# First version: two-layer graph network with the adjacency packed to bits in SBUF, run on hand-placed semaphores across all five engines, with a guarded fallback for non-0/1 input

A Trainium2 kernel in raw Bass, reviewed for correctness before it was run.

## The reference

~~~python
import numpy as np
import jax
import jax.numpy as jnp
def _softmax(x, axis=-1):
    return jax.nn.softmax(x, axis=axis)
def _gelu(x):
    return jax.nn.gelu(x, approximate=True)
def _silu(x):
    return jax.nn.silu(x)
def _sigmoid(x):
    return jax.nn.sigmoid(x)
def _layernorm(x, axis=-1, eps=1e-05):
    m = jnp.mean(x, axis=axis, keepdims=True)
    v = jnp.var(x, axis=axis, keepdims=True)
    return (x - m) / jnp.sqrt(v + eps)
def _scatter_add(tgt, idx, src, axis=0):
    return tgt.at[idx].add(src)
def _segment_sum(src, seg, n):
    return jax.ops.segment_sum(src, seg, n)
kernel_name = 'mk_adj_resnorm_d2_adj_r2_68d674'
def setup_inputs(seed: int=0):
    np.random.seed(seed)
    _w = jnp.asarray
    def _rec_inputs():
        import jax
        import jax.numpy as jnp
        _gk = jax.random.key(seed)
        x = -0.000929 + 1 * jax.random.normal(jax.random.fold_in(_gk, 1), (8192, 64), jnp.float32)
        _a = jax.random.bernoulli(jax.random.fold_in(_gk, 2), 0.000488281, (8192, 8192))
        _a = jnp.logical_or(_a, jnp.swapaxes(_a, -1, -2))
        _a = jnp.logical_or(_a, jnp.eye(8192, dtype=bool))
        _af = _a.astype(jnp.float32)
        adj = _af
        return (x, adj)
    x, adj = _rec_inputs()
    def _L0_gnn_setup():
        import jax, jax.numpy as jnp
        import numpy as np
        N = 8192
        D_IN = 64
        D_OUT = 64
        EDGE_P = 0.002
        key = jax.random.key(seed)
        kx, ka, kw = jax.random.split(key, 3)
        X = jax.random.normal(kx, (N, D_IN), dtype=jnp.float32)
        adj = (jax.random.uniform(ka, (N, N)) < EDGE_P).astype(jnp.float32)
        W = jax.random.normal(kw, (D_OUT, 2 * D_IN), dtype=jnp.float32) * (1.0 / np.sqrt(2 * D_IN))
        return {'X': X, 'adj': adj, 'W': W}
    _L0_gnn_all = _L0_gnn_setup()
    _L0_gnn_in = {k: v for k, v in _L0_gnn_all.items() if k in ('W',)}
    del _L0_gnn_all
    def _L1_gnn_setup():
        import jax, jax.numpy as jnp
        import numpy as np
        N = 8192
        IN_C = 64
        OUT_C = 64
        key = jax.random.key(seed)
        k1, k2, k3 = jax.random.split(key, 3)
        x = jax.random.normal(k1, (N, IN_C), dtype=jnp.float32)
        adj = jax.random.uniform(k2, (N, N), dtype=jnp.float32)
        scale = jnp.sqrt(6.0 / (IN_C + OUT_C))
        weight = jax.random.uniform(k3, (IN_C, OUT_C), dtype=jnp.float32, minval=-scale, maxval=scale)
        return {'x': x, 'adj': adj, 'weight': weight}
    _L1_gnn_all = _L1_gnn_setup()
    _L1_gnn_in = {k: v for k, v in _L1_gnn_all.items() if k in ('weight',)}
    del _L1_gnn_all
    return {'x': x, 'adj': adj, 'L0_gnn_W': _L0_gnn_in['W'], 'L1_gnn_weight': _L1_gnn_in['weight']}
def reference(x, adj, L0_gnn_W, L1_gnn_weight):
    import jax
    import jax.numpy as jnp
    def _L0_gnn_ref(X, adj, W):
        import jax, jax.numpy as jnp
        import numpy as np
        N = 8192
        D_IN = 64
        D_OUT = 64
        EDGE_P = 0.002
        deg = jnp.sum(adj, axis=1, keepdims=True)
        nb_agg = adj @ X / jnp.maximum(deg, 1.0)
        X_cat = jnp.concatenate([X, nb_agg], axis=1)
        out = X_cat @ W.T
        return jax.nn.relu(out)
    def _L1_gnn_ref(x, adj, weight):
        import jax, jax.numpy as jnp
        import numpy as np
        N = 8192
        IN_C = 64
        OUT_C = 64
        agg = adj @ x
        return agg @ weight
    x = _layernorm(x + _L0_gnn_ref(x, adj, L0_gnn_W), axis=-1)
    x = _layernorm(x + _L1_gnn_ref(x, adj, L1_gnn_weight), axis=-1)
    return x
_drawn_inputs = setup_inputs
def setup_inputs(seed=0):
    import zlib
    import numpy as np
    out = dict(_drawn_inputs(seed))
    spreads = {}
    factors = {}
    for name, (base, spread) in spreads.items():
        noise = np.random.default_rng([zlib.crc32(name.encode()), seed]).standard_normal(out[name].shape)
        drawn = base * np.exp(spread * noise) if base else spread * noise
        out[name] = jnp.asarray(drawn.astype(out[name].dtype))
    for name, factor in factors.items():
        out[name] = (out[name] * factor).astype(out[name].dtype)
    return out
~~~

## The kernel

A first version; none has passed the check yet.

The kernel reads the 8192×8192 adjacency from HBM once. It packs each 128×128 block into 16-bit words with a matmul against powers of two, and spreads the bits back into fp8 values of 2.0 as the stationary operand of the aggregation. Features are split into three bf16 parts to keep fp32 accuracy, and the factor 2 cancels in the degree division and in a layer norm with 4·eps. Layer-1 features that are already finished join the first pass, so the second pass covers only the remaining blocks. A check that every entry is 0 or 1 selects a slow exact path when it fails.

~~~python
from contextlib import ExitStack
import numpy as np
import concourse.bass as bass
from concourse import mybir
P = 128
N = 8192
D = 64
NB = N // P
NPAIR = NB // 2
EPS = 1e-5
HALF = N // 2
HB = NB // 2
SLOTS = 4
BITS = 16
WPB = P // BITS
UPB = WPB // 2
SHIFTS = 8
TWO_FP8 = 6
TWO_MASK = 0x40404040
GROUPS = 4
PPG = NPAIR // GROUPS
SPG = NB // GROUPS
LAG = 4
KNOWN = [max(0, SPG * g - LAG) for g in range(GROUPS)]
XW = 3 * D + 1
ZW = 3 * D
XZ = XW + ZW + 1
GCH = 512
GQ = GCH // P
GN = N // GCH
def pack_weights():
    w = np.zeros((P, WPB), np.float32)
    for i in range(P):
        w[i, (i % BITS) // 2] = 2.0 ** (8 * (i % 2) + i // BITS)
    return w
def gnn_kernel(nc, x, adj, w0, w1, packw_in, ident_in, out):
    fp32, bf16, u8 = mybir.dt.float32, mybir.dt.bfloat16, mybir.dt.uint8
    u16, u32, i32, fp8 = mybir.dt.uint16, mybir.dt.uint32, mybir.dt.int32, mybir.dt.float8e4
    ALU = mybir.AluOpType
    ACT = mybir.ActivationFunctionType
    AX = mybir.AxisListType.X
    ds = bass.ds
    ctx = ExitStack()
    with ctx:
        def sb(name, shape, dt):
            return ctx.enter_context(nc.sbuf_tensor(name, shape, dt))
        def pb(name, shape, dt):
            return ctx.enter_context(nc.psum_tensor(name, shape, dt))
        def sem(name):
            return ctx.enter_context(nc.semaphore(name))
        raw = [sb(f"raw{c}", [P, HALF], fp32) for c in range(SLOTS)]
        words = [sb(f"words{g}", [P, SPG, (NB - KNOWN[g]) * WPB], u16) for g in range(GROUPS)]
        words_now = sb("words_now", [P, 2, NB * WPB], u16)
        spread = sb("spread", [P, 2, NB, SHIFTS, UPB], u32)
        xz = sb("xz", [P, NB, XZ], bf16)
        resid = sb("resid", [P, NB, D], fp32)
        verdict = sb("verdict", [P, HALF], u8)
        bad = sb("bad", [P, 2 * NB], fp32)
        bad_row = sb("bad_row", [P, 1], fp32)
        flag = sb("flag", [1, 1], i32)
        ident = sb("ident", [P, P], fp32)
        packw_f = sb("packw_f", [P, WPB], fp32)
        packw = sb("packw", [P, WPB], bf16)
        ones = sb("ones", [P, 1], fp32)
        eps1 = sb("eps1", [P, 1], fp32)
        eps4 = sb("eps4", [P, 1], fp32)
        w0_sb = sb("w0_sb", [D, 2 * D], fp32)
        w0T = sb("w0T", [2 * D, D], fp32)
        w1_sb = sb("w1_sb", [D, D], fp32)
        agg = sb("agg", [P, 2, D], fp32)
        part = sb("part", [P, 2, D], fp32)
        part_kept = sb("part_kept", [P, 2, D], fp32)
        deg = sb("deg", [P, 2], fp32)
        deg_inv = sb("deg_inv", [P, 2], fp32)
        cat = sb("cat", [P, 2, 2 * D], fp32)
        catT = sb("catT", [2 * D, 2 * P], fp32)
        h = sb("h", [P, 2, D], fp32)
        stats = sb("stats", [P, 2, 6], fp32)
        meanvar = sb("meanvar", [P, 2, 2], fp32)
        std = sb("std", [P, 2], fp32)
        rstd = sb("rstd", [P, 2], fp32)
        x1 = sb("x1", [P, 2, D], fp32)
        x1_twice = sb("x1_twice", [P, 2, D], fp32)
        x1T = sb("x1T", [D, 2 * P], fp32)
        z_rest = sb("z_rest", [P, 2, D], fp32)
        ps_words = [pb(f"ps_words{i}", [P, 512], fp32) for i in range(2)]
        ps_agg = [pb(f"ps_agg{i}", [P, 512], fp32) for i in range(2)]
        ps_catT = pb("ps_catT", [P, 512], fp32)
        ps_lin0 = pb("ps_lin0", [P, 512], fp32)
        ps_x1T = pb("ps_x1T", [P, 512], fp32)
        ps_z = pb("ps_z", [P, 512], fp32)
        ps_lin0_v = ps_lin0[:, 0:2 * D].rearrange("p (a f) -> p a f", a=2)
        ps_z_v = ps_z[:, 0:2 * D].rearrange("p (a f) -> p a f", a=2)
        QX = NB // 2
        x_rest = [words[1 + q][:, :, :].rearrange("p a b -> p (a b)")[:, 0:QX * D * 2].bitcast(fp32)
                  .rearrange("p (j f) -> p j f", f=D) for q in range(2)]
        raw_in = [sem(f"raw_in{c}") for c in range(SLOTS)]
        x_in = sem("x_in")
        const_in = sem("const_in")
        out_written = sem("out_written")
        consts_made = sem("consts_made")
        w0_transposed = sem("w0_transposed")
        w0T_copied = sem("w0T_copied")
        x_hi_stored = sem("x_hi_stored")
        x_rest_made = sem("x_rest_made")
        x_mid_stored = sem("x_mid_stored")
        x_split = sem("x_split")
        half_packed = sem("half_packed")
        half_checked = sem("half_checked")
        words_copied = sem("words_copied")
        spread_done = sem("spread_done")
        product_done = sem("product_done")
        agg_read = sem("agg_read")
        deg_inverted = sem("deg_inverted")
        cat_written = sem("cat_written")
        cat_transposed = sem("cat_transposed")
        catT_copied = sem("catT_copied")
        lin0_done = sem("lin0_done")
        h_written = sem("h_written")
        stats_written = sem("stats_written")
        var_ready = sem("var_ready")
        std_ready = sem("std_ready")
        rstd_ready = sem("rstd_ready")
        normed = sem("normed")
        x1_doubled = sem("x1_doubled")
        resid_written = sem("resid_written")
        x1_transposed = sem("x1_transposed")
        x1T_copied = sem("x1T_copied")
        z_done = sem("z_done")
        z_hi_stored = sem("z_hi_stored")
        z_rest_made = sem("z_rest_made")
        z_mid_stored = sem("z_mid_stored")
        z_stored = sem("z_stored")
        bad_counted = sem("bad_counted")
        bad_summed = sem("bad_summed")
        flag_ready = sem("flag_ready")
        g_x_in = sem("g_x_in")
        g_chunk_in = sem("g_chunk_in")
        g_chunk_free = sem("g_chunk_free")
        g_row_summed = sem("g_row_summed")
        g_transposed = sem("g_transposed")
        g_copied = sem("g_copied")
        g_partial = sem("g_partial")
        g_added = sem("g_added")
        g_dve = sem("g_dve")
        g_rows_ready = sem("g_rows_ready")
        g_pe = sem("g_pe")
        g_act = sem("g_act")
        g_out = sem("g_out")
        block = ctx.enter_context(nc.Block())
        x_rows = x.rearrange("(j p) f -> p j f", p=P)
        out_rows = out.rearrange("(j p) f -> p j f", p=P)
        adj_stripes = adj.rearrange("(i p) n -> p i n", p=P)
        def apart(eng):
            eng.wait_ge(consts_made, 3)
        g_x = raw[0][:, 0:NB * D].rearrange("p (j f) -> p j f", f=D)
        g_x1 = raw[1][:, 0:NB * D].rearrange("p (j f) -> p j f", f=D)
        g_z = raw[2][:, 0:NB * D].rearrange("p (j f) -> p j f", f=D)
        g_chunk = raw[3][:, 0:GCH]
        g_chunkT = raw[3][:, GCH:2 * GCH]
        g_acc = agg[:, 0, :]
        g_rowsum = deg_inv[:, 1:2]
        @block.sync
        def _(sp):
            def load_half(t, c):
                stripe, half = 2 * t + c // 2, c % 2
                sp.dma_start(raw[c][:, :], adj_stripes[:, ds(stripe, 1), half * HALF:(half + 1) * HALF]
                             .rearrange("p a n -> p (a n)")).then_inc(raw_in[c], 16)
            sp.dma_start(packw_f[:, :], packw_in).then_inc(const_in, 16)
            load_half(0, 0)
            load_half(0, 1)
            sp.dma_start(resid[:, :, :], x_rows).then_inc(x_in, 16)
            sp.dma_start(ident[:, :], ident_in).then_inc(const_in, 16)
            sp.dma_start(w0_sb[:, :], w0).then_inc(const_in, 16)
            sp.dma_start(w1_sb[:, :], w1).then_inc(const_in, 16)
            load_half(0, 2)
            load_half(0, 3)
            with sp.Fori(1, NPAIR) as t:
                for c in range(SLOTS):
                    sp.wait_ge(half_packed, SLOTS * t + (c + 1 - SLOTS))
                    sp.wait_ge(half_checked, SLOTS * t + (c + 1 - SLOTS))
                    load_half(t, c)
            def store_pair(v):
                sp.dma_start(out_rows[:, ds(2 * v, 2), :], x1[:, :, :]).then_inc(out_written, 16)
            with sp.Fori(0, NPAIR) as v:
                sp.wait_ge(normed, v + (NPAIR + 1))
                store_pair(v)
            sp.wait_ge(out_written, 16 * NPAIR)
            sp.wait_ge(flag_ready, 1)
            taken = sp.value_load(flag[0:1, 0:1], min_val=0, max_val=1)
            with sp.If(taken != 0):
                sp.dma_start(g_x, x_rows).then_inc(g_x_in, 16)
                for layer in range(2):
                    with sp.Fori(0, NB) as i:
                        with sp.Fori(0, GN) as c:
                            n = i * GN + c + layer * NB * GN
                            sp.wait_ge(g_chunk_free, n + 1)
                            sp.wait_ge(g_row_summed, n + 1)
                            sp.dma_start(g_chunk, adj_stripes[:, ds(i, 1), ds(c * GCH, GCH)]
                                         .rearrange("p a n -> p (a n)")).then_inc(g_chunk_in, 16)
                        if layer == 1:
                            sp.wait_ge(g_rows_ready, i + 1)
                            sp.dma_start(out_rows[:, ds(i, 1), :].rearrange("p a f -> p (a f)"), x1[:, 0, :])\
                              .then_inc(g_out, 16)
                sp.wait_ge(g_out, 16 * NB)
        @block.tensor
        def _(pe):
            raw_hi = [r[:, :].bitcast(bf16) for r in raw]
            blocks = [spread[:, s, :, :, :].rearrange("p j s c -> p (j s c)").bitcast(fp8) for s in range(2)]
            def pack(t, s):
                if not isinstance(t, int) or t > 0:
                    pe.wait_ge(words_copied, 2 * t + (s - 1))
                for half in range(2):
                    c = 2 * s + half
                    pe.wait_ge(raw_in[c], 16 * t + 16)
                    for b in range(HB):
                        j = half * HB + b
                        last = nc.tensor.matmul(ps_words[s][:, j * WPB:(j + 1) * WPB],
                                                raw_hi[c][:, 2 * P * b + 1:2 * P * (b + 1):2], packw[:, :],
                                                start=True, stop=True)
                    last.then_inc(half_packed, 1)
            def product(t, s, known):
                pe.wait_ge(spread_done, 2 * t + (s + 1))
                if not isinstance(t, int) or t > 0:
                    pe.wait_ge(agg_read, 2 * t + (s - 1))
                apart(pe)
                for j in range(NB):
                    w = XW + ZW if j < known else XW
                    last = nc.tensor.matmul(ps_agg[s][:, 0:w], blocks[s][:, j * P:(j + 1) * P], xz[:, j, 0:w],
                                            start=(j == 0), stop=(j == NB - 1))
                last.then_inc(product_done, 1)
            def product2(t, s, known, lo, hi):
                if lo == known:
                    pe.wait_ge(spread_done, 2 * t + (s + 1 + NB))
                    pe.wait_ge(agg_read, 2 * t + (s - 1 + NB))
                apart(pe)
                for j in range(lo, hi):
                    last = nc.tensor.matmul(ps_agg[s][:, 0:ZW], blocks[s][:, j * P:(j + 1) * P],
                                            xz[:, j, XW:XW + ZW], start=(j == known), stop=(j == NB - 1))
                if hi == NB:
                    last.then_inc(product_done, 1)
            def transpose_cat(w):
                pe.wait_ge(cat_written, w + 1)
                if not isinstance(w, int) or w > 0:
                    pe.wait_ge(catT_copied, w)
                for s in range(2):
                    last = nc.tensor.transpose(ps_catT[:, s * P:(s + 1) * P], cat[:, s, :], ident[:, :])
                last.then_inc(cat_transposed, 1)
            def linear0(w):
                pe.wait_ge(catT_copied, w + 1)
                if not isinstance(w, int) or w > 0:
                    pe.wait_ge(h_written, w)
                for s in range(2):
                    last = nc.tensor.matmul(ps_lin0[:, s * D:(s + 1) * D], catT[:, s * P:(s + 1) * P], w0T[:, :],
                                            start=True, stop=True)
                last.then_inc(lin0_done, 1)
            def transpose_x1(w):
                pe.wait_ge(normed, w + 1)
                if not isinstance(w, int) or w > 0:
                    pe.wait_ge(x1T_copied, w)
                apart(pe)
                for s in range(2):
                    last = nc.tensor.transpose(ps_x1T[0:D, s * P:(s + 1) * P], x1[:, s, :], ident[:, :])
                last.then_inc(x1_transposed, 1)
            def linear1(w):
                pe.wait_ge(x1T_copied, w + 1)
                if not isinstance(w, int) or w > 0:
                    pe.wait_ge(z_rest_made, w)
                for s in range(2):
                    last = nc.tensor.matmul(ps_z[:, s * D:(s + 1) * D], x1T[:, s * P:(s + 1) * P], w1_sb[:, :],
                                            start=True, stop=True)
                last.then_inc(z_done, 1)
            def pair_body(v, known):
                transpose_x1(v - 2)
                pack(v, 1)
                linear1(v - 2)
                product(v, 0, known)
                transpose_cat(v - 1)
                pack(v + 1, 0)
                linear0(v - 1)
                product(v, 1, known)
            pe.wait_ge(consts_made, 3)
            pack(0, 0)
            pack(0, 1)
            pe.wait_ge(const_in, 16 * 4)
            nc.tensor.transpose(ps_x1T[:, 0:D], w0_sb[:, :], ident[0:D, 0:D]).then_inc(w0_transposed, 1)
            pe.wait_ge(w0T_copied, 1)
            pe.wait_ge(x_split, 2)
            product(0, 0, 0)
            pack(1, 0)
            product(0, 1, 0)
            pack(1, 1)
            product(1, 0, 0)
            transpose_cat(0)
            pack(2, 0)
            linear0(0)
            product(1, 1, 0)
            for g in range(GROUPS):
                if g > 0:
                    pe.wait_ge(z_stored, KNOWN[g] // 2)
                with pe.Fori(max(2, g * PPG), min((g + 1) * PPG, NPAIR - 1)) as v:
                    pair_body(v, KNOWN[g])
            v, known = NPAIR - 1, KNOWN[GROUPS - 1]
            transpose_x1(v - 2)
            pack(v, 1)
            linear1(v - 2)
            product(v, 0, known)
            transpose_cat(v - 1)
            linear0(v - 1)
            product(v, 1, known)
            transpose_x1(v - 1)
            linear1(v - 1)
            product2(0, 0, 0, 0, NB // 2)
            transpose_cat(v)
            linear0(v)
            product2(0, 0, 0, NB // 2, NB - LAG)
            transpose_x1(v)
            linear1(v)
            pe.wait_ge(z_stored, NPAIR)
            product2(0, 0, 0, NB - LAG, NB)
            product2(0, 1, 0, 0, NB)
            pe.wait_ge(bad_counted, 1)
            nc.tensor.matmul(ps_lin0[0:1, 0:1], bad_row[:, :], ones[:, :], start=True, stop=True)\
              .then_inc(bad_summed, 1)
            for g in range(GROUPS):
                with pe.Fori(max(1, g * PPG), (g + 1) * PPG) as v:
                    for s in range(2):
                        product2(v, s, KNOWN[g], KNOWN[g], NB)
            pe.wait_ge(flag_ready, 1)
            taken = pe.value_load(flag[0:1, 0:1], min_val=0, max_val=1)
            with pe.If(taken != 0):
                pe.wait_ge(out_written, 16 * NPAIR)
                pe.wait_ge(g_x_in, 16)
                pe.sem_inc(g_chunk_free, 1)
                for layer, source in enumerate((g_x, g_z)):
                    with pe.Fori(0, NB) as i:
                        with pe.Fori(0, GN) as c:
                            n = i * GN + c + layer * NB * GN
                            pe.wait_ge(g_chunk_in, 16 * n + 16)
                            pe.wait_ge(g_added, n + 1)
                            for q in range(GQ):
                                last = nc.tensor.transpose(ps_words[0][:, q * P:(q + 1) * P],
                                                           g_chunk[:, q * P:(q + 1) * P], ident[:, :])
                            last.then_inc(g_chunk_free, 1)
                            pe.wait_ge(g_copied, n + 1)
                            for q in range(GQ):
                                last = nc.tensor.matmul(ps_agg[0][:, 0:D], g_chunkT[:, q * P:(q + 1) * P],
                                                        source[:, ds(c * GQ + q, 1), :].rearrange("p a f -> p (a f)"),
                                                        start=(q == 0), stop=(q == GQ - 1))
                            last.then_inc(g_partial, 1)
                        if layer == 0:
                            pe.wait_ge(g_dve, 3 * i + 2)
                            nc.tensor.transpose(ps_catT[:, 0:P], cat[:, 0, :], ident[:, :]).then_inc(g_pe, 1)
                            pe.wait_ge(g_act, 4 * i + 1)
                            nc.tensor.matmul(ps_lin0[:, 0:D], catT[:, 0:P], w0T[:, :], start=True, stop=True)\
                              .then_inc(g_pe, 1)
                            pe.wait_ge(g_dve, 3 * i + 4)
                            nc.tensor.transpose(ps_x1T[0:D, 0:P], x1[:, 0, :], ident[:, :]).then_inc(g_pe, 1)
                            pe.wait_ge(g_act, 4 * i + 3)
                            nc.tensor.matmul(ps_z[:, 0:D], x1T[:, 0:P], w1_sb[:, :], start=True, stop=True)\
                              .then_inc(g_pe, 1)
                    if layer == 0:
                        pe.wait_ge(g_rows_ready, 1)
        @block.scalar
        def _(act):
            def copy_words(t, s, g):
                stripe_in_group = 2 * t + (s - SPG * g)
                act.wait_ge(half_packed, 4 * t + (2 * s + 2))
                if not isinstance(t, int) or t > 0:
                    act.wait_ge(spread_done, 2 * t + (s - 1))
                nc.scalar.activation(words_now[:, s, :], ps_words[s][:, :], ACT.Copy)
                nc.scalar.activation(words[g][:, ds(stripe_in_group, 1), :].rearrange("p a b -> p (a b)"),
                                     ps_words[s][:, KNOWN[g] * WPB:NB * WPB], ACT.Copy).then_inc(words_copied, 1)
            def copy_catT(w):
                act.wait_ge(cat_transposed, w + 1)
                if not isinstance(w, int) or w > 0:
                    act.wait_ge(lin0_done, w)
                nc.scalar.activation(catT[:, :], ps_catT[:, 0:2 * P], ACT.Copy).then_inc(catT_copied, 1)
            def copy_x1T(w):
                act.wait_ge(x1_transposed, w + 1)
                if not isinstance(w, int) or w > 0:
                    act.wait_ge(z_done, w)
                nc.scalar.activation(x1T[:, :], ps_x1T[0:D, 0:2 * P], ACT.Copy).then_inc(x1T_copied, 1)
            def standard_deviation(n, eps):
                act.wait_ge(var_ready, n + 1)
                if not isinstance(n, int) or n > 0:
                    act.wait_ge(rstd_ready, n)
                nc.scalar.activation(std[:, :], meanvar[:, :, 1], ACT.Sqrt, bias=eps[:, :]).then_inc(std_ready, 1)
            def store_z_hi(w):
                act.wait_ge(z_done, w + 1)
                nc.scalar.activation(xz[:, ds(2 * w, 2), XW:XW + D], ps_z_v, ACT.Copy).then_inc(z_hi_stored, 1)
            def pair_body(u, g):
                copy_catT(u - 2)
                copy_words(u, 0, g)
                standard_deviation(u - 2, eps1)
                copy_x1T(u - 2)
                copy_words(u, 1, g)
                store_z_hi(u - 2)
            act.wait_ge(consts_made, 3)
            copy_words(0, 0, 0)
            act.wait_ge(x_in, 16)
            for q in range(2):
                nc.scalar.activation(xz[:, q * QX:(q + 1) * QX, 0:D], resid[:, q * QX:(q + 1) * QX, :], ACT.Copy)\
                  .then_inc(x_hi_stored, 1)
            for q in range(2):
                act.wait_ge(x_rest_made, q + 1)
                nc.scalar.activation(xz[:, q * QX:(q + 1) * QX, D:2 * D], x_rest[q], ACT.Copy)\
                  .then_inc(x_mid_stored, 1)
            copy_words(0, 1, 0)
            act.wait_ge(w0_transposed, 1)
            nc.scalar.activation(w0T[:, :], ps_x1T[:, 0:D], ACT.Copy).then_inc(w0T_copied, 1)
            copy_words(1, 0, 0)
            copy_words(1, 1, 0)
            for g in range(GROUPS):
                with act.Fori(max(2, g * PPG), (g + 1) * PPG) as u:
                    pair_body(u, g)
            w = NPAIR - 2
            copy_catT(w)
            standard_deviation(w, eps1)
            copy_x1T(w)
            store_z_hi(w)
            copy_catT(w + 1)
            standard_deviation(w + 1, eps1)
            copy_x1T(w + 1)
            store_z_hi(w + 1)
            with act.Fori(0, NPAIR) as v:
                standard_deviation(v + NPAIR, eps4)
            act.wait_ge(flag_ready, 1)
            taken = act.value_load(flag[0:1, 0:1], min_val=0, max_val=1)
            with act.If(taken != 0):
                act.wait_ge(out_written, 16 * NPAIR)
                for layer in range(2):
                    with act.Fori(0, NB) as i:
                        with act.Fori(0, GN) as c:
                            n = i * GN + c + layer * NB * GN
                            act.wait_ge(g_chunk_free, n + 2)
                            nc.scalar.activation(g_chunkT, ps_words[0][:, :], ACT.Copy).then_inc(g_copied, 1)
                        if layer == 0:
                            act.wait_ge(g_pe, 4 * i + 1)
                            nc.scalar.activation(catT[:, 0:P], ps_catT[:, 0:P], ACT.Copy).then_inc(g_act, 1)
                            act.wait_ge(g_dve, 3 * i + 3)
                            nc.scalar.activation(std[:, 0:1], meanvar[:, 0, 1:2], ACT.Sqrt, bias=eps1[:, :])\
                              .then_inc(g_act, 1)
                            act.wait_ge(g_pe, 4 * i + 3)
                            nc.scalar.activation(x1T[:, 0:P], ps_x1T[0:D, 0:P], ACT.Copy).then_inc(g_act, 1)
                            act.wait_ge(g_pe, 4 * i + 4)
                            nc.scalar.activation(g_z[:, ds(i, 1), :].rearrange("p a f -> p (a f)"), ps_z[:, 0:D],
                                                 ACT.Copy).then_inc(g_act, 1)
                        else:
                            act.wait_ge(g_dve, i + (3 * NB + 2))
                            nc.scalar.activation(std[:, 0:1], meanvar[:, 0, 1:2], ACT.Sqrt, bias=eps1[:, :])\
                              .then_inc(g_act, 1)
        @block.vector
        def _(dve):
            now_lanes = [words_now[:, s, :].bitcast(u32).rearrange("p (j c) -> p j c", c=UPB) for s in range(2)]
            def check(t, s, half):
                c = 2 * s + half
                dve.wait_ge(raw_in[c], 16 * t + 16)
                nc.vector.scalar_tensor_tensor(verdict[:, :], raw[c][:, :], 0.0, raw[c][:, :], ALU.is_gt, ALU.not_equal,
                                               accum_out=bad[:, ds(4 * t + c, 1)]).then_inc(half_checked, 1)
            def spread_bits(s, lanes, first):
                for k in range(SHIFTS):
                    op = ALU.logical_shift_left if k <= TWO_FP8 else ALU.logical_shift_right
                    last = nc.vector.tensor_scalar(spread[:, s, first:NB, k, :], lanes, abs(TWO_FP8 - k), TWO_MASK,
                                                   op, ALU.bitwise_and)
                last.then_inc(spread_done, 1)
            def spread_now(t, s):
                dve.wait_ge(words_copied, 2 * t + (s + 1))
                if not isinstance(t, int) or t > 0:
                    dve.wait_ge(product_done, 2 * t + (s - 1))
                spread_bits(s, now_lanes[s], 0)
            def spread_kept(v, s, g):
                dve.wait_ge(product_done, 2 * v + (s - 1 + NB))
                kept = words[g][:, ds(2 * v + (s - SPG * g), 1), :].rearrange("p a b -> p (a b)")\
                    .bitcast(u32).rearrange("p (j c) -> p j c", c=UPB)
                spread_bits(s, kept, KNOWN[g])
            def read_sums(w, s, with_z):
                dve.wait_ge(product_done, 2 * w + (s + 1))
                if s == 0 and (not isinstance(w, int) or w > 0):
                    dve.wait_ge(cat_written, w)
                nc.vector.tensor_reduce(agg[:, s, :], ps_agg[s][:, 0:3 * D].rearrange("p (k f) -> p f k", k=3),
                                        axis=AX, op=ALU.add)
                if with_z:
                    nc.vector.tensor_reduce(part[:, s, :], ps_agg[s][:, XW:XW + ZW].rearrange("p (k f) -> p f k", k=3),
                                            axis=AX, op=ALU.add)
                nc.vector.tensor_scalar(deg[:, s:s + 1], ps_agg[s][:, 3 * D:3 * D + 1], 2.0, None, ALU.max)\
                  .then_inc(agg_read, 1)
            def invert_degree(w):
                dve.wait_ge(agg_read, 2 * w + 2)
                nc.vector.reciprocal(deg_inv[:, :], deg[:, :]).then_inc(deg_inverted, 1)
            def moments(n):
                dve.wait_ge(h_written, n + 1)
                for s in range(2):
                    last = nc.vector.bn_stats(stats[:, s, :], h[:, s, :])
                last.then_inc(stats_written, 1)
                dve.wait_ge(stats_written, n + 1)
                apart(dve)
                for s in range(2):
                    last = nc.vector.bn_aggr(meanvar[:, s, :], stats[:, s, :])
                last.then_inc(var_ready, 1)
            def residual1(w):
                dve.wait_ge(lin0_done, w + 1)
                if not isinstance(w, int) or w > 0:
                    dve.wait_ge(normed, w)
                nc.vector.scalar_tensor_tensor(h[:, :, :], ps_lin0_v, 0.0, resid[:, ds(2 * w, 2), :], ALU.max, ALU.add)\
                  .then_inc(h_written, 1)
                moments(w)
            def invert_std(n):
                dve.wait_ge(std_ready, n + 1)
                nc.vector.reciprocal(rstd[:, :], std[:, :]).then_inc(rstd_ready, 1)
            def z_minus_hi(w):
                dve.wait_ge(z_hi_stored, w + 1)
                if not isinstance(w, int) or w > 0:
                    dve.wait_ge(z_stored, w)
                nc.vector.tensor_tensor(z_rest[:, :, :], ps_z_v, xz[:, ds(2 * w, 2), XW:XW + D], ALU.subtract)\
                  .then_inc(z_rest_made, 1)
            def pair_body(u, with_z):
                for half in range(2):
                    check(u, 0, half)
                residual1(u - 2)
                spread_now(u, 0)
                invert_std(u - 2)
                read_sums(u - 1, 0, with_z)
                for half in range(2):
                    check(u, 1, half)
                z_minus_hi(u - 2)
                spread_now(u, 1)
                read_sums(u - 1, 1, with_z)
                invert_degree(u - 1)
            dve.wait_ge(const_in, 16 * 1)
            nc.vector.memset(ones[:, :], 1.0)
            nc.vector.memset(eps1[:, :], EPS).then_inc(consts_made, 1)
            nc.vector.memset(eps4[:, :], 4 * EPS).then_inc(consts_made, 1)
            nc.vector.memset(xz[:, :, 3 * D:3 * D + 1], 1.0)
            dve.wait_ge(const_in, 16 * 4)
            nc.vector.tensor_copy(packw[:, :], packw_f[:, :]).then_inc(consts_made, 1)
            for half in range(2):
                check(0, 0, half)
            spread_now(0, 0)
            for q in range(2):
                dve.wait_ge(x_hi_stored, q + 1)
                nc.vector.tensor_tensor(x_rest[q], resid[:, q * QX:(q + 1) * QX, :], xz[:, q * QX:(q + 1) * QX, 0:D],
                                        ALU.subtract).then_inc(x_rest_made, 1)
            for q in range(2):
                dve.wait_ge(x_mid_stored, q + 1)
                nc.vector.tensor_tensor(xz[:, q * QX:(q + 1) * QX, 2 * D:3 * D], x_rest[q],
                                        xz[:, q * QX:(q + 1) * QX, D:2 * D], ALU.subtract).then_inc(x_split, 1)
            for half in range(2):
                check(0, 1, half)
            spread_now(0, 1)
            for half in range(2):
                check(1, 0, half)
            spread_now(1, 0)
            read_sums(0, 0, False)
            for half in range(2):
                check(1, 1, half)
            spread_now(1, 1)
            read_sums(0, 1, False)
            invert_degree(0)
            with dve.Fori(2, PPG + 1) as u:
                pair_body(u, False)
            with dve.Fori(PPG + 1, NPAIR) as u:
                pair_body(u, True)
            w = NPAIR - 2
            dve.wait_ge(half_checked, 4 * NPAIR)
            nc.vector.tensor_reduce(bad_row[:, :], bad[:, :], axis=AX, op=ALU.add).then_inc(bad_counted, 1)
            residual1(w)
            spread_kept(0, 0, 0)
            invert_std(w)
            read_sums(w + 1, 0, True)
            spread_kept(0, 1, 0)
            z_minus_hi(w)
            read_sums(w + 1, 1, True)
            invert_degree(w + 1)
            residual1(w + 1)
            invert_std(w + 1)
            z_minus_hi(w + 1)
            def read_sums2(v, s):
                dve.wait_ge(product_done, 2 * v + (s + 1 + NB))
                nc.vector.tensor_reduce(agg[:, s, :], ps_agg[s][:, 0:ZW].rearrange("p (k f) -> p f k", k=3),
                                        axis=AX, op=ALU.add).then_inc(agg_read, 1)
            def residual2(v):
                dve.wait_ge(agg_read, 2 * v + (2 + NB))
                dve.wait_ge(normed, v + NPAIR)
                nc.vector.tensor_tensor(h[:, :, :], agg[:, :, :], resid[:, ds(2 * v, 2), :], ALU.add)\
                  .then_inc(h_written, 1)
                moments(v + NPAIR)
            def pair_body2(v, g):
                spread_kept(v, 0, g)
                read_sums2(v - 1, 0)
                spread_kept(v, 1, g)
                read_sums2(v - 1, 1)
                residual2(v - 1)
                invert_std(v - 1 + NPAIR)
            dve.wait_ge(resid_written, NPAIR)
            for g in range(GROUPS):
                with dve.Fori(max(1, g * PPG), (g + 1) * PPG) as v:
                    pair_body2(v, g)
            read_sums2(NPAIR - 1, 0)
            read_sums2(NPAIR - 1, 1)
            dve.wait_ge(bad_summed, 1)
            nc.vector.tensor_scalar(flag[:, :], ps_lin0[0:1, 0:1], 0.0, None, ALU.is_gt).then_inc(flag_ready, 1)
            residual2(NPAIR - 1)
            invert_std(2 * NPAIR - 1)
            dve.wait_ge(flag_ready, 1)
            taken = dve.value_load(flag[0:1, 0:1], min_val=0, max_val=1)
            with dve.If(taken != 0):
                dve.wait_ge(out_written, 16 * NPAIR)
                dve.wait_ge(g_x_in, 16)
                dve.sem_inc(g_row_summed, 1)
                dve.sem_inc(g_added, 1)
                nc.vector.memset(deg_inv[:, :], 0.0).then_inc(g_dve, 1)
                def g_normalise(rows, m):
                    nc.vector.bn_stats(stats[:, 0, :], h[:, 0, :]).then_inc(stats_written, 1)
                    dve.drain()
                    nc.vector.bn_aggr(meanvar[:, 0, :], stats[:, 0, :]).then_inc(g_dve, 1)
                    dve.wait_ge(g_act, m)
                    nc.vector.reciprocal(rstd[:, 0:1], std[:, 0:1])
                    dve.drain()
                    return nc.vector.tensor_scalar(rows, h[:, 0, :], meanvar[:, 0, 0:1], rstd[:, 0:1],
                                                   ALU.subtract, ALU.mult)
                for layer in range(2):
                    with dve.Fori(0, NB) as i:
                        nc.vector.memset(g_acc, 0.0)
                        nc.vector.memset(deg[:, 0:1], 0.0)
                        dve.drain()
                        with dve.Fori(0, GN) as c:
                            n = i * GN + c + layer * NB * GN
                            dve.wait_ge(g_chunk_in, 16 * n + 16)
                            nc.vector.tensor_reduce(g_rowsum, g_chunk, axis=AX, op=ALU.add).then_inc(g_row_summed, 1)
                            dve.drain()
                            nc.vector.tensor_tensor(deg[:, 0:1], deg[:, 0:1], g_rowsum, ALU.add)
                            dve.wait_ge(g_partial, n + 1)
                            nc.vector.tensor_tensor(g_acc, g_acc, ps_agg[0][:, 0:D], ALU.add).then_inc(g_added, 1)
                            dve.drain()
                        if layer == 0:
                            nc.vector.tensor_scalar(deg[:, 1:2], deg[:, 0:1], 1.0, None, ALU.max)
                            dve.drain()
                            nc.vector.reciprocal(deg_inv[:, 0:1], deg[:, 1:2])
                            nc.vector.tensor_copy(cat[:, 0, 0:D], g_x[:, ds(i, 1), :].rearrange("p a f -> p (a f)"))
                            dve.drain()
                            nc.vector.tensor_scalar(cat[:, 0, D:2 * D], g_acc, deg_inv[:, 0:1], None, ALU.mult)\
                              .then_inc(g_dve, 1)
                            dve.wait_ge(g_pe, 4 * i + 2)
                            nc.vector.scalar_tensor_tensor(h[:, 0, :], ps_lin0[:, 0:D], 0.0,
                                                           g_x[:, ds(i, 1), :].rearrange("p a f -> p (a f)"),
                                                           ALU.max, ALU.add)
                            dve.drain()
                            g_normalise(x1[:, 0, :], 4 * i + 2).then_inc(g_dve, 1)
                            dve.drain()
                            nc.vector.tensor_copy(g_x1[:, ds(i, 1), :].rearrange("p a f -> p (a f)"), x1[:, 0, :])
                            dve.wait_ge(g_act, 4 * i + 4)
                        else:
                            nc.vector.tensor_tensor(h[:, 0, :], g_acc,
                                                    g_x1[:, ds(i, 1), :].rearrange("p a f -> p (a f)"), ALU.add)
                            dve.drain()
                            g_normalise(x1_twice[:, 0, :], i + (4 * NB + 1))
                            dve.drain()
                            nc.vector.tensor_copy(x1[:, 0, :], x1_twice[:, 0, :]).then_inc(g_rows_ready, 1)
                    if layer == 0:
                        nc.vector.memset(x1[:, 1, :], 0.0).then_inc(g_rows_ready, 1)
        @block.gpsimd
        def _(pool):
            def write_cat(w, with_z):
                pool.wait_ge(deg_inverted, w + 1)
                if not isinstance(w, int) or w > 0:
                    pool.wait_ge(cat_transposed, w)
                apart(pool)
                if with_z:
                    nc.gpsimd.tensor_copy(part_kept[:, :, :], part[:, :, :])
                nc.gpsimd.tensor_copy(cat[:, :, 0:D], resid[:, ds(2 * w, 2), :])
                nc.gpsimd.tensor_tensor(cat[:, :, D:2 * D], agg[:, :, :],
                                        deg_inv[:, :].unsqueeze(2).to_broadcast([P, 2, D]), ALU.mult)\
                  .then_inc(cat_written, 1)
            def normalise(n):
                pool.wait_ge(rstd_ready, n + 1)
                apart(pool)
                for s in range(2):
                    last = nc.gpsimd.tensor_scalar(x1[:, s, :], h[:, s, :], meanvar[:, s, 0:1], rstd[:, s:s + 1],
                                                   ALU.subtract, ALU.mult)
                last.then_inc(normed, 1)
            def keep_x1(w, with_z):
                if not isinstance(w, int) or w > 0:
                    pool.wait_ge(x1_transposed, w)
                normalise(w)
                pool.wait_ge(normed, w + 1)
                apart(pool)
                if with_z:
                    nc.gpsimd.tensor_tensor(x1_twice[:, :, :], x1[:, :, :], x1[:, :, :], ALU.add)\
                      .then_inc(x1_doubled, 1)
                    pool.wait_ge(x1_doubled, w - (PPG - 1))
                    apart(pool)
                    nc.gpsimd.tensor_tensor(resid[:, ds(2 * w, 2), :], x1_twice[:, :, :], part_kept[:, :, :], ALU.add)\
                      .then_inc(resid_written, 1)
                else:
                    nc.gpsimd.tensor_tensor(resid[:, ds(2 * w, 2), :], x1[:, :, :], x1[:, :, :], ALU.add)\
                      .then_inc(resid_written, 1)
            def store_z(w):
                pool.wait_ge(z_rest_made, w + 1)
                apart(pool)
                nc.gpsimd.tensor_copy(xz[:, ds(2 * w, 2), XW + D:XW + 2 * D], z_rest[:, :, :])\
                  .then_inc(z_mid_stored, 1)
                pool.wait_ge(z_mid_stored, w + 1)
                apart(pool)
                nc.gpsimd.tensor_tensor(xz[:, ds(2 * w, 2), XW + 2 * D:XW + 3 * D], z_rest[:, :, :],
                                        xz[:, ds(2 * w, 2), XW + D:XW + 2 * D], ALU.subtract).then_inc(z_stored, 1)
            write_cat(0, False)
            with pool.Fori(2, PPG + 1) as u:
                keep_x1(u - 2, False)
                store_z(u - 2)
                write_cat(u - 1, False)
            keep_x1(PPG - 1, False)
            store_z(PPG - 1)
            write_cat(PPG, True)
            with pool.Fori(PPG + 2, NPAIR + 1) as u:
                keep_x1(u - 2, True)
                store_z(u - 2)
                write_cat(u - 1, True)
            keep_x1(NPAIR - 1, True)
            store_z(NPAIR - 1)
            pool.wait_ge(x1_transposed, NPAIR)
            normalise(NPAIR)
            with pool.Fori(1, NPAIR) as v:
                pool.wait_ge(out_written, 16 * v)
                normalise(v + NPAIR)
_INS = ['x', 'adj', 'L0_gnn_W', 'L1_gnn_weight']
def kernel(**inputs):
    import numpy as _np
    import concourse.bacc as _bacc
    from concourse import mybir as _mybir
    from concourse.bass_utils import run_bass_kernel_spmd as _run
    nc = _bacc.Bacc("TRN2", target_bir_lowering=False, num_devices=1)
    arrays, args = {}, []
    named = [(name, _np.ascontiguousarray(inputs[name])) for name in _INS]
    named += [("pack_weights", pack_weights()), ("identity", _np.eye(P, dtype=_np.float32))]
    for name, a in named:
        arrays[f"in_{name}_dram"] = a
        args.append(nc.dram_tensor(f"in_{name}_dram", a.shape, _mybir.dt.from_np(a.dtype), kind="ExternalInput").ap())
    args.append(nc.dram_tensor("out_0_dram", (N, D), _mybir.dt.float32, kind="ExternalOutput").ap())
    gnn_kernel(nc, *args)
    r = _run(nc, [arrays], core_ids=[0])
    return r.results[0]["out_0_dram"]
~~~

## The check

The check is the build for the chip, then a run in the instruction-level simulator with its race detector on. The run must end, and the outputs must be finite and agree with the reference within bounds. The ways it can end:

A. it passes
B. a data race: two accesses to the same memory (SBUF, PSUM or DRAM) that nothing orders, a PSUM bank conflict among them
C. a semaphore race: a wait that different increments can meet, or an increment or clear that is not ordered with a wait and can change what the wait sees
D. deadlock or hang: instructions wait on each other for ever, whether the build finds the cycle, the simulator stops, or the run times out
E. NaN or inf turns up in an output or on the way
F. wrong values: finite, but they differ from the reference by more than the check allows
G. a read of memory that was never written or still holds another tile's data, or an access out of bounds
H. the build refuses the kernel: no space, an operand or instruction that the hardware rules do not allow, or a check of the builder such as low-precision accumulation
I. the chip stops the program with an error

## The review, before the run

**Space.** The large buffers are `raw` 65,536 B, `words` 44,032, `xz` 49,408, `spread` 16,384, `resid` 16,384 and `verdict` 4,096. With the small tiles the total is about 207,000 B per partition, against about 212,992 usable. Eight PSUM tensors fill eight banks.

**Packing.** Row i goes to byte i%16, bit i//16. Shifting bit k to bit 6 and masking with `0x40404040` puts fp8 2.0 at column 16k+b = i. Word sums reach at most 65535, so fp32 and u16 hold them exactly. The partition index is the adjacency column, so no symmetry is assumed.

**Raw slots.** `load_half(t,c)` waits for `half_packed` and `half_checked` ≥ 4(t-1)+c+1. Both counters rise in exactly that order, and there is one semaphore per slot with one DMA in flight. Safe.

**Spread and products.** `spread_now(t,s)` waits `product_done` ≥ 2t+s-1, and the second pass adds 64. `product` waits `agg_read` ≥ 2t+s-1, which is the previous reader of that bank. Safe.

**Known z.** KNOWN is 0, 12, 28, 44, and PE waits `z_stored` ≥ 6, 14, 22. Before pair 8, PE has issued `linear1(5)`, so six pairs can finish without further PE progress. No deadlock. Blocks 44–59 in `product2(0,0,0,NB//2,NB-LAG)` are ordered by `cat_written` ≥ 32, which follows `store_z(30)` on Pool. The last four blocks wait for `z_stored` ≥ 32.

**Tail.** The `bad_row` matmul reuses `ps_lin0`. PE has already waited `normed` ≥ 32, which follows `residual1(31)`. Stores are serialised: Pool waits `out_written` ≥ 16v before rewriting `x1`.

**Same-engine read after write.** `stats`, `agg`/`deg`, `x1`, `x1_twice` and the z middle part each wait on their own semaphore. `part_kept` is ordered through the chain `cat_written` → PE → Act → DVE → `rstd_ready`. Consecutive writes to `verdict` rely only on in-order DVE.

**Reused memory.** `x_rest` lies in `words[1]` and `words[2]` (4096 of 6656 and 4608 u16). Act overwrites them only from pair 8, after later `spread_done` counts.

**Numerics.** 2A·x over max(2·deg, 2) gives the mean aggregation. The second layer normalises 2·x1 + 2·A·z with `eps4`, which is equivalent to the reference. The three-part bf16 split carries about 24 bits.

**Build doubts.** These are the fp8 stationary operand against a bf16 moving operand, `bitcast(u32)` on a register-offset slice, the integer mask immediate, and `value_load` on PE. In `product`, z columns stop accumulating at `known` while `stop` is set on a narrower matmul. The written-bits still give the right sum.

**Least trusted: `const_in`.** SP issues four DMAs that each add 16 to it: `packw_f`, `ident`, `w0_sb` and `w1_sb`. No wait separates them. PE's `pe.wait_ge(const_in, 16 * 4)` and the DVE wait before the `packw` copy ask for the full 64, which only all four completions can give.

DVE, however, opens with `dve.wait_ge(const_in, 16 * 1)`. Four unordered transfers can bring the count to 16: `packw_f` alone, `ident` alone, or a mixture of partial engine increments. The Trainium skill's DMA page says completion is not FIFO per issuing engine. It also says that two in-flight DMAs sharing a semaphore can satisfy an intermediate wait before the earlier one has landed.

No data depends on that wait, since only memsets follow it before the wait for 64. Wrong values or a data race therefore do not result. The wait itself remains ambiguous, which is what a semaphore check would reject. If the detector treats SP's DMAs as one ordered queue, or judges only data accesses, the kernel has a good chance to pass.

All other counters except `g_out` have one incrementing engine, or one DMA in flight at a time; `g_out` is waited for only at its total, `16 * NB`.

Chances: A 0.27, B 0.09, C 0.43, D 0.04, E 0.02, F 0.05, G 0.02, H 0.07, I 0.01.

Forecast: C

## The result

The version failed with a semaphore race.

~~~text
SemaphoreRace: DVE (I-3505) waits for semaphore $105 const_in >= 16, which can be met by SP (I-52) (incremented it to 16) and also by SP (I-56) (incremented it to 32): on hardware the wait may pass after either.
~~~

## The repair

A later version passed the same check. Against the failing version:

~~~diff
--- before.py
+++ after.py
@@ -152,7 +152,7 @@
         out_rows = out.rearrange("(j p) f -> p j f", p=P)
         adj_stripes = adj.rearrange("(i p) n -> p i n", p=P)
         def apart(eng):
-            eng.wait_ge(consts_made, 3)
+            eng.nop(nofuse=True)
         g_x = raw[0][:, 0:NB * D].rearrange("p (j f) -> p j f", f=D)
         g_x1 = raw[1][:, 0:NB * D].rearrange("p (j f) -> p j f", f=D)
         g_z = raw[2][:, 0:NB * D].rearrange("p (j f) -> p j f", f=D)
@@ -355,6 +355,7 @@
                             nc.tensor.matmul(ps_lin0[:, 0:D], catT[:, 0:P], w0T[:, :], start=True, stop=True)\
                               .then_inc(g_pe, 1)
                             pe.wait_ge(g_dve, 3 * i + 4)
+                            apart(pe)
                             nc.tensor.transpose(ps_x1T[0:D, 0:P], x1[:, 0, :], ident[:, :]).then_inc(g_pe, 1)
                             pe.wait_ge(g_act, 4 * i + 3)
                             nc.tensor.matmul(ps_z[:, 0:D], x1T[:, 0:P], w1_sb[:, :], start=True, stop=True)\
@@ -456,6 +457,8 @@
             def check(t, s, half):
                 c = 2 * s + half
                 dve.wait_ge(raw_in[c], 16 * t + 16)
+                if not isinstance(t, int) or 4 * t + c > 0:
+                    dve.wait_ge(half_checked, 4 * t + c)
                 nc.vector.scalar_tensor_tensor(verdict[:, :], raw[c][:, :], 0.0, raw[c][:, :], ALU.is_gt, ALU.not_equal,
                                                accum_out=bad[:, ds(4 * t + c, 1)]).then_inc(half_checked, 1)
             def spread_bits(s, lanes, first):
@@ -527,7 +530,6 @@
                 spread_now(u, 1)
                 read_sums(u - 1, 1, with_z)
                 invert_degree(u - 1)
-            dve.wait_ge(const_in, 16 * 1)
             nc.vector.memset(ones[:, :], 1.0)
             nc.vector.memset(eps1[:, :], EPS).then_inc(consts_made, 1)
             nc.vector.memset(eps4[:, :], 4 * EPS).then_inc(consts_made, 1)
~~~

## Which parts matter

Each of these was run through the same check:

- the repair without its part at lines 155 to 155 (from `eng.wait_ge(consts_made, 3)`) of the failing version: passed the check
- the repair without its part at lines 358 to 358 (from `nc.tensor.transpose(ps_x1T[0:D, 0:P], x1[:, 0, :], ident[:, :]).then_i`) of the failing version: passed the check
- only the part of the repair at lines 530 to 530 (from `dve.wait_ge(const_in, 16 * 1)`) of the failing version: failed with a data race ("RaceCondition: Single-core race (core 0) / WRITE(verdict) without proper synchronization with prior op WRITE(verdict) which is DVE instruction #6, but this WRITE is only synchronized with DVE instructions through #0. / Prior Instruction I-3511 : DVE TensorScalarPtr wait:S[raw_in0]>=16 out=[dt.uint8@verdict_set:[[4096, 128], [1, 4096]], dt.float32@bad_set:[[128, 128], [1, 1]]] in=[dt.float32@raw0_set:[[4096, 128], [1, 4096]], 0, dt.float32@raw0_set:[[4096, 128], [1, 4096]]] op0=AluOpType.is_gt reverse0=False op1=AluOpType.not_equal reverse1=False apply_tr")
- the repair without its part at lines 459 to 459 (from `nc.vector.scalar_tensor_tensor(verdict[:, :], raw[c][:, :], 0.0, raw[c`) of the failing version: failed with a data race ("RaceCondition: Single-core race (core 0) / WRITE(verdict) without proper synchronization with prior op WRITE(verdict) which is DVE instruction #6, but this WRITE is only synchronized with DVE instructions through #0. / Prior Instruction I-3512 : DVE TensorScalarPtr wait:S[raw_in0]>=16 out=[dt.uint8@verdict_set:[[4096, 128], [1, 4096]], dt.float32@bad_set:[[128, 128], [1, 1]]] in=[dt.float32@raw0_set:[[4096, 128], [1, 4096]], 0, dt.float32@raw0_set:[[4096, 128], [1, 4096]]] op0=AluOpType.is_gt reverse0=False op1=AluOpType.not_equal reverse1=False apply_tr")
- only the part of the repair at lines 155 to 155 (from `eng.wait_ge(consts_made, 3)`) of the failing version: failed with a semaphore race, as before
- only the part of the repair at lines 358 to 358 (from `nc.tensor.transpose(ps_x1T[0:D, 0:P], x1[:, 0, :], ident[:, :]).then_i`) of the failing version: failed with a semaphore race, as before

## Why

**The fault.** SP puts four DMAs on one semaphore. The loads of `packw_f`, `ident`, `w0_sb` and `w1_sb` each end in `.then_inc(const_in, 16)`, and nothing waits between them, so the total is 64. DVE opens its stream with `dve.wait_ge(const_in, 16 * 1)`, a quarter of that total.

A count of 16 names no particular transfer. `packw_f` may land first, `ident` may land first, or partial increments of several transfers may add up to 16.

**The message.** It says that `const_in >= 16` "can be met by SP (I-52) (incremented it to 16) and also by SP (I-56) (incremented it to 32)". If SP's DMAs are numbered one after another in code order, I-52 is the load of `packw_f`. The two raw halves and `resid` are I-53 to I-55, and I-56 is the load of `ident`. The message names no tile, so this mapping rests on that numbering.

The waits for `16 * 4` on PE and DVE are unambiguous, because only all four completions give 64.

**What removes it.** The repair deletes the wait at line 530. Nothing depended on it. After it come memsets of `ones`, `eps1`, `eps4` and one column of `xz`, none of which these DMAs write. The one DVE read of `packw_f`, `nc.vector.tensor_copy(packw[:, :], packw_f[:, :])`, comes after `dve.wait_ge(const_in, 16 * 4)`. The deletion is therefore a cure: the ambiguous wait is gone and no needed order goes with it. Raising the wait to 64 should also remove the ambiguity (not run).

**A second fault behind the first.** With only line 530 deleted, the check failed with a data race, a write of `verdict` against an earlier write of `verdict`. The repair without the part at line 459 failed the same way.

Every `check` writes the whole of `verdict`. The prior instruction in the message waits for `raw_in0` ≥ 16 and reads `raw0`, so it is `check(0, 0, 0)`. The printed part of the message does not show the second write; the next writer in code order is `check(0, 0, 1)`, which waits only for `raw_in[1]`, a count that SP's DMA raises. No semaphore ties it to the previous check, and the detector does not accept DVE program order as ordering for these two writes.

The repair adds `dve.wait_ge(half_checked, 4 * t + c)`. `half_checked` rises by one per check, and checks run in the order c = 0, 1, 2, 3 within each t. The check with index 4t+c therefore waits for exactly the checks before it, and the very first is exempted. This wait gives the detector a real order. It protects no data, because no line reads `verdict`; only `bad`, written through `accum_out`, is used.

**What has nothing to do with it.** Changing `apart` from a wait on `consts_made` to a nop (line 155) is not needed to pass: the repair without it passed. The extra `apart(pe)` before the fallback transpose (line 358) is not needed to pass either: the repair without it passed. Each of these alone left the semaphore race in place.

**What is not settled.** The deletion at line 530 and the new wait in `check` together, without the other two parts, were not run. The runs that drop one other part at a time suggest that the pair is enough. The added `half_checked` wait with line 530 kept was also not run. Whether the fallback branch is right is not shown by these runs.

## On a chip

By the code, this wait would do no harm on a chip: whichever transfer meets it, only memsets of unrelated tiles follow before the wait for the full 64. The ambiguity itself is real, since the Trainium skill's DMA page says that increments of several in-flight DMAs sharing a semaphore can fill a count before the intended one has landed; a read of `packw_f` placed behind this wait could have seen stale bytes. The overlapping writes to `verdict` look harmless too, by the code, because nothing reads that tile.

## The review in hindsight

The forecast was right, and the named place was the one in the tool's message. The deciding step was to count four unordered increments of 16 against the wait for 16, and then to separate "does data depend on it" from "is the wait ambiguous". The review saw that only memsets follow and still judged that a semaphore check would reject the wait.

The runs show one flaw. The review wrote "Consecutive writes to `verdict` rely only on in-order DVE." and left it there, with no judgement and only 0.09 on a data race. It then said that if the detector "judges only data accesses, the kernel has a good chance to pass". The run with only the `const_in` wait deleted contradicts that: it failed on exactly these writes.

The code gave the hint. `moments` waits on `stats_written` between two DVE instructions, and `invert_degree` waits on `agg_read`, so in these places the kernel orders dependent DVE accesses by semaphore. `check` rewrites the whole of `verdict` each time and waits only on `raw_in[c]`.

## What to carry to other kernels

When several DMAs in flight share one semaphore, a wait for less than their full total names no transfer, and the checker rejected one here although no data hung on it; wait for the total, use a semaphore per transfer, or drop a wait that guards nothing. List every wait value on a shared DMA semaphore against the sum of the increments that can have been issued by then. Treat a scratch output that is written again and again and never read like any other buffer: back-to-back writes from one engine were reported as a race until a semaphore wait ordered them. The first report can hide another, so go on reading after finding one fault.
